# A change to a kernel

A Trainium2 kernel in Tile for eight cores. Each change is traced through the code before it is run; then its result is given, and at the end why.

## The inputs

From the reference program:

~~~python
kernel_name = 'mk_hybrid_d1_jaxref_r4_d1583c'
~~~

The reference program's inputs, by name, type and shape, before any split over the cores:

~~~text
L0_attn_a_x: bfloat16 [2, 2048, 256]
L0_attn_a_Wqkv: bfloat16 [256, 768]
L0_attn_a_bqkv: bfloat16 [768]
L0_attn_a_Wout: bfloat16 [256, 256]
L0_attn_a_bout: bfloat16 [256]
L0_attn_a_omega: bfloat16 [2, 16, 16, 32]
L0_attn_a_quad_nodes: bfloat16 [2]
L0_attn_a_quad_weights: bfloat16 [2]
L0_attn_b_Wqkv: bfloat16 [768, 256]
L0_attn_b_bqkv: bfloat16 [768]
L0_attn_b_Wo: bfloat16 [256, 256]
L0_attn_b_bo: bfloat16 [256]
L0_attn_b_wq: bfloat16 [16]
L0_attn_b_wk: bfloat16 [16]
L0_ffn_gate_w: bfloat16 [256, 8]
L0_ffn_w0: bfloat16 [256, 256]
L0_ffn_b0: bfloat16 [256]
L0_ffn_w1: bfloat16 [256, 256]
L0_ffn_b1: bfloat16 [256]
~~~

## The kernel

This version passes the check below.

~~~python
from contextlib import ExitStack
import numpy as np
from concourse import bass, mybir
from concourse.libnrt import PhysicalAddress, get_dma_mask_from_physical
from concourse.kernels.custom_comms.operand import DstId, remote_transfer
BF = mybir.dt.bfloat16
F32 = mybir.dt.float32
I32 = mybir.dt.int32
AF = mybir.ActivationFunctionType
ALU = mybir.AluOpType
AX = mybir.AxisListType
PE, ACT, DVE, POOL = (
    mybir.EngineType.PE,
    mybir.EngineType.Activation,
    mybir.EngineType.DVE,
    mybir.EngineType.Pool,
)
GROUPS = [list(range(8))]
E20 = float(np.exp(20.0))
EM20 = float(np.exp(-20.0))
OUT_BLOCKS = ((0, 1), (2,), (3,))
SAFE = 64.0
def input_shard_spec():
    return {"L0_attn_a_x": ("core_a", ("core_b", "hbm"), None)}
class K:
    def __init__(self, tc, ins, outs):
        self.tc, self.nc, self.ins, self.out = tc, tc.nc, ins, outs[0]
    def t(self, shape, dt, name, tag=None, pool=None):
        return (pool or self.cur).tile(shape, dt, name=name, tag=tag or name)
    def ps(self, shape, dt=F32, which="mm"):
        return self.pools[which].tile(shape, dt, name=which, tag=which)
    def rsqrt(self, out, src, scale=1.0, eps=None):
        nc = self.nc
        nc.scalar.activation(out, src, AF.Ln, scale=scale, bias=0.0 if eps is None else eps)
        self.last_ln = nc.scalar.activation(out, out, AF.Exp, scale=-0.5)
    def stats(self, xs, name):
        nc, n = self.nc, len(xs)
        st = self.t([128, n, 6], F32, name + "_st")
        mv = self.t([128, n, 2], F32, name + "_mv")
        rs = self.t([128, n], F32, name + "_rs")
        for i, x in enumerate(xs):
            nc.vector.bn_stats(st[:, i], x)
            nc.vector.bn_aggr(mv[:, i], st[:, i])
        if self.has_ln:
            self.rsqrt(rs[:], mv[:, :, 1], eps=self.eps5)
        else:
            nc.gpsimd.tensor_scalar(rs[:], mv[:, :, 1], 1e-5, 1.0, ALU.add, ALU.mult)
            nc.gpsimd.tensor_tensor(rs[:], rs[:], self.minus_half, ALU.pow)
        return mv, rs
    def layernorm(self, x, name):
        mv, rs = self.stats([x], name)
        h = self.t([128, 256], BF, name + "_h")
        self.nc.vector.tensor_scalar(h[:], x, mv[:, 0, 0:1], rs[:, 0:1], ALU.subtract, ALU.mult)
        return h
    def transpose_to(self, dst, srcs, copy, which="tr"):
        nc, n = self.nc, len(srcs)
        p = self.ps([128, n, 128], BF, which)
        for i, s in enumerate(srcs):
            nc.tensor.transpose(p[:, i], s, self.ident)
        return copy(dst, p[:])
    def after(self, later, earlier):
        self.tc.add_manual_dep(
            later.ins,
            earlier.ins.name,
            mybir.DependencyInfo(mybir.DependencyClass.NoSync, mybir.DependencyReason.DATA),
            reason="issue order",
        )
    def vcopy(self, dst, src):
        return self.nc.vector.tensor_copy(dst, src)
    def acopy(self, dst, src):
        return self.nc.scalar.copy(dst, src)
    def linear(self, dst, hT, w, key, o=0, res=None):
        nc, n = self.nc, dst.shape[-1]
        if key is not None:
            nc.tensor.matmul(dst, self.row0, self.bias(key, n, o), start=True, stop=False)
        if res is not None:
            nc.tensor.matmul(dst, self.ident, res, start=False, stop=False)
        for k in range(2):
            nc.tensor.matmul(dst, hT[:, k], w[:, k, o : o + n], start=key is None and k == 0, stop=k == 1)
    def exchange3(self, recv, own, sem):
        tc, cc = self.tc, self.cc
        for arm in tc.SwitchCoreId([POOL], n=128):
            p = arm.pa.phys
            tr = []
            for j in (1, 2, 3):
                d = PhysicalAddress.from_phys(p ^ j)
                mask = (0x1F << (5 * (j - 1))) & get_dma_mask_from_physical(p, p ^ j)
                assert mask.bit_count() == 5
                tr.append(
                    remote_transfer(
                        dst_ids=[DstId(rid=d.rid, pnc=d.pnc)],
                        dma_engine_mask=mask,
                        remote_sem=sem.sem,
                        src=own,
                        dst=recv[j - 1],
                    )
                )
            cc.remote_dma_fused(tr)
        cc.wait_inc(sem, 15, acquire=[r for r in recv])
    def setup(self):
        nc, ins = self.nc, self.ins
        t = self.t
        x = ins["L0_attn_a_x"]
        self.xb = t([128, 4, 256], BF, "xb")
        xr = x[:].flatten_outer_dims().rearrange("(t p) d -> p t d", p=128)
        for i in range(4):
            (nc.sync if i % 2 == 0 else nc.scalar).dma_start(self.xb[:, i], xr[:, i])
        self.has_ln = True
        nc.scalar.preload_act_table_set("natural_log_exp_and_others")
        con = t([128, 5], F32, "con", pool=self.sb)
        nc.vector.memset(con[:, 3:4], float(np.log(2.0)))
        nc.vector.memset(con[:, 4:5], -0.5)
        self.ln2, self.minus_half = con[:, 3:4], con[:, 4:5]
        nc.vector.memset(con[:, 0:1], 1e-5)
        nc.vector.memset(con[:, 1:2], 1e-6)
        nc.vector.memset(con[:, 2:3], 1.0)
        self.eps5, self.eps6, self.one = con[:, 0:1], con[:, 1:2], con[:, 2:3]
        self.expo = t([128, 2], F32, "expo")
        nc.vector.memset(self.expo[:, 0:2], 0.5)
        self.rows = t([128, 2560], BF, "rows")
        nc.vector.memset(self.rows[:], 0.0)
        cst = t([128, 384], BF, "cst")
        self.ident, self.tri, self.row0 = cst[:, :128], cst[:, 128:256], cst[:, 256:384]
        nc.gpsimd.memset(cst[:, 0:256], 1.0)
        for dst, op in ((self.ident, ALU.is_equal), (self.tri, ALU.is_ge)):
            nc.gpsimd.affine_select(
                dst, dst, pattern=[[1, 128]], compare_op=op, fill=0.0, base=0, channel_multiplier=-1
            )
        nc.vector.memset(self.row0, 0.0)
        nc.vector.memset(cst[0:1, 256:384], 1.0)
        c = np.zeros((16, 128), np.float32)
        for q in range(128):
            if q % 32 < 16:
                c[q % 16, q] = 1.0
        sel = t([16, 128], BF, "sel")
        self.sel16 = sel[:]
        p = np.arange(128)
        f = np.zeros((128, 4), np.float32)
        f[:, 0] = (p // 16) % 2 == 0
        f[:, 1] = (p // 16) % 2 == 1
        f[:, 2] = (p // 32) % 2 == 0
        f[:, 3] = (p // 32) % 2 == 1
        cf = t([128, 4], F32, "cf")
        rm = np.zeros((8, 128, 3), np.float32)
        for r in range(8):
            for j in (1, 2, 3):
                rm[r, :, j - 1] = ((r % 4) ^ j) < (r % 4)
        self.rmask = t([128, 3], F32, "rmask")
        tab = nc.inline_tensor(rm.reshape(8 * 128, 3), name="rank_tab")
        def wload(name, key, eng, o):
            w = ins[key]
            tl = t([128, 2, w.shape[1]], BF, name)
            eng.dma_start(tl[:], w[:].rearrange("(c p) o -> p c o", p=128))
            return tl
        off = 0
        self.roff = {}
        for key in ("L0_attn_a_bqkv", "L0_attn_a_bout", "L0_ffn_b0", "L0_ffn_b1", "L0_attn_b_bqkv"):
            b = ins[key]
            n = b.shape[0]
            self.roff[key] = off
            if off == 0:
                nc.scalar.dma_start(self.rows[0:1, 0:n], b[:].unsqueeze(0))
            off += n
        self.Wqkv = wload("Wqkv", "L0_attn_a_Wqkv", nc.sync, 768)
        nd = t([128, 2], BF, "nd")
        wt = t([128, 2], BF, "wt")
        nc.sync.dma_start(nd[:], ins["L0_attn_a_quad_nodes"][:].partition_broadcast(128))
        nc.sync.dma_start(wt[:], ins["L0_attn_a_quad_weights"][:].partition_broadcast(128))
        nc.sync.dma_start(cf[:], nc.inline_tensor(f, name="cst_f")[:])
        om = t([128, 2, 2, 32], BF, "om")
        for r in range(2):
            nc.sync.dma_start(
                om[:, :, r], ins["L0_attn_a_omega"][:][r].rearrange("h d m -> (h d) m").rearrange("(c p) m -> p c m", p=128)
            )
        self.Wout = wload("Wout", "L0_attn_a_Wout", nc.sync, 256)
        self.gw = wload("gw", "L0_ffn_gate_w", nc.sync, 8)
        w0 = wload("w0", "L0_ffn_w0", nc.sync, 256)
        w1 = wload("w1", "L0_ffn_w1", nc.sync, 256)
        wb = t([128, 6, 256], BF, "wb")
        nc.sync.dma_start(wb[:], ins["L0_attn_b_Wqkv"][:].rearrange("(c p) i -> p c i", p=128))
        wo = wload("wo", "L0_attn_b_Wo", nc.sync, 256)
        wqc = t([16, 2], BF, "wqc")
        wqr = t([1, 2, 16], BF, "wqr")
        for i, key in enumerate(("L0_attn_b_wq", "L0_attn_b_wk")):
            nc.sync.dma_start(wqr[:, i], ins[key][:].unsqueeze(0))
            nc.sync.dma_start(wqc[:, i : i + 1], ins[key][:].unsqueeze(1))
        for key, o in self.roff.items():
            if o:
                nc.sync.dma_start(self.rows[0:1, o : o + ins[key].shape[0]], ins[key][:].unsqueeze(0))
        nc.gpsimd.dma_start(sel[:], nc.inline_tensor(c, name="cst_sel")[:])
        pid = nc.sync.partition_id()
        nc.sync.dma_start(self.rmask[:], tab[bass.ds(pid * 128, 128), :])
        self.bo = t([128, 256], BF, "bo", pool=self.sb)
        nc.sync.dma_start(self.bo[:], ins["L0_attn_b_bo"][:].partition_broadcast(128))
        self.raw = (nd, wt, cf, om)
        self.raw_w = (w0, w1, wb, wo, wqc, wqr)
    def setup_features(self, earlier):
        nc, t = self.nc, self.t
        nd, wt, cf, om = self.raw
        sq = t([128, 2], F32, "sq")
        sqh = t([128, 2], F32, "sqh")
        first = nc.vector.tensor_scalar(sq[:], nd[:], 0.0, 2.0, ALU.max, ALU.mult)
        self.after(first, earlier)
        nc.gpsimd.tensor_tensor(sqh[:], sq[:], self.expo[:, 0:2], ALU.pow)
        self.OM = t([128, 2, 2, 2, 32], BF, "OM")
        for par in range(2):
            for r in range(2):
                nc.gpsimd.tensor_scalar(
                    self.OM[:, :, par, r], om[:, :, r], sqh[:, r : r + 1], cf[:, par : par + 1], ALU.mult, ALU.mult
                )
        fs = t([128, 4], F32, "fs")
        tmp = t([128, 2], F32, "fs_t")
        for i, src in enumerate((nd, wt)):
            nc.gpsimd.tensor_tensor(tmp[:], src[:], cf[:, 2:4], ALU.mult)
            nc.gpsimd.tensor_tensor(fs[:, i : i + 1], tmp[:, 0:1], tmp[:, 1:2], ALU.add)
        nc.gpsimd.tensor_scalar(fs[:, 2:3], fs[:, 0:1], -1.0, None, ALU.mult)
        nc.gpsimd.tensor_scalar(fs[:, 3:4], fs[:, 1:2], 0.0, 1.0 / 32.0, ALU.max, ALU.mult)
        self.neg_s, self.F = fs[:, 2:3], fs[:, 3:4]
    def setup_pads(self):
        nc, t = self.nc, self.t
        self.Va = t([128, 4, 16, 17], BF, "Va")
        nc.gpsimd.memset(self.Va[:, :, :, 16:17], 1.0)
        self.St = t([128, 4, 8, 34], BF, "St")
        nc.gpsimd.memset(self.St[:], 0.0)
        self.pads = []
        for i in range(4):
            qp = t([128, 32, 32], BF, "b_pad%d" % i)
            nc.gpsimd.memset(qp[:, 0:16, 16:32], 0.0)
            nc.gpsimd.memset(qp[:, 16:32, 16:32], 1.0)
            self.pads.append(qp)
        self.Vp = t([128, 4, 4, 16, 32], BF, "Vp", pool=self.sb)
        for j in range(4):
            nc.gpsimd.memset(self.Vp[:, j, :, :, 16:32], 1.0)
    def setup_weights(self, earlier):
        nc, t = self.nc, self.t
        w0, w1, wb, wo, wqc, wqr = self.raw_w
        self.W01T = t([128, 2, 512], BF, "W01T")
        self.WbT = t([128, 2, 768], BF, "WbT")
        self.WoT = t([128, 2, 256], BF, "WoT")
        self.turns = []
        for k in range(2):
            ks = slice(128 * k, 128 * k + 128)
            self.turns += [
                (
                    self.W01T[:, k].rearrange("p (n q) -> p n q", q=128),
                    [w0[:, 0, ks], w0[:, 1, ks], w1[:, 0, ks], w1[:, 1, ks]],
                    lambda d, s: nc.scalar.mul(d, s, 0.5),
                ),
                (self.WbT[:, k].rearrange("p (n q) -> p n q", q=128), [wb[:, c, ks] for c in range(6)], self.acopy),
                (self.WoT[:, k].rearrange("p (n q) -> p n q", q=128), [wo[:, 0, ks], wo[:, 1, ks]], self.acopy),
            ]
        b0 = self.roff["L0_ffn_b0"]
        halved = nc.vector.tensor_scalar(self.rows[:, b0 : b0 + 512], self.rows[:, b0 : b0 + 512], 0.5, None, ALU.mult)
        self.after(halved, earlier)
        wq = self.ps([128, 2], F32, "ev")
        nc.tensor.matmul(wq[:], self.sel16, wqc[:], start=True, stop=True)
        wqs = t([128, 2], F32, "wqs")
        nc.vector.tensor_copy(wqs[:], wq[:])
        self.wqk = t([128, 1], F32, "wqk")
        nc.gpsimd.tensor_tensor(self.wqk[:], wqs[:, 0:1], wqs[:, 1:2], ALU.mult)
        pr = t([1, 16], F32, "wpr")
        self.after(nc.vector.tensor_tensor(pr[:], wqr[:, 0], wqr[:, 1], ALU.mult), earlier)
        mxw = t([1, 1], F32, "wmx")
        nc.vector.reduce_max(mxw[:], pr[:], axis=AX.X, apply_absolute_value=True)
        self.flag = t([1, 1], I32, "wflag")
        nc.vector.tensor_scalar(self.flag[:], mxw[:], SAFE / 16.0, None, ALU.is_gt)
    def bias(self, key, n=None, o=0):
        off = self.roff[key] + o
        return self.rows[:, off : off + n]
    def sum_squares(self, ss, qk, n, pool):
        nc = self.nc
        sqr = self.t([128, 512], F32, "sqr%d" % n)
        nc.scalar.activation(sqr[:], qk, AF.Square)
        nc.vector.reduce_sum(ss, sqr[:].rearrange("p (h d) -> p h d", d=16), axis=AX.X)
    def stage_a_qkv(self):
        nc, t = self.nc, self.t
        qkT = t([128, 4, 512], BF, "qkT")
        hTs, qks = [], []
        st = t([128, 4, 6], F32, "ln1_st")
        mv = t([128, 4, 2], F32, "ln1_mv")
        for i in range(4):
            nc.vector.bn_stats(st[:, i], self.xb[:, i])
            nc.vector.bn_aggr(mv[:, i], st[:, i])
        rs = t([128, 4], F32, "ln1_rs")
        self.rsqrt(rs[:], mv[:, :, 1], eps=self.eps5)
        for i in range(4):
            h = t([128, 256], BF, "ln1h%d" % i)
            applied = nc.vector.tensor_scalar(
                h[:], self.xb[:, i], mv[:, i, 0:1], rs[:, i : i + 1], ALU.subtract, ALU.mult
            )
            hT = t([128, 2, 128], BF, "a_hT%d" % i)
            self.transpose_to(hT[:], [h[:, 0:128], h[:, 128:256]], self.acopy if i % 2 else self.vcopy)
            hTs.append(hT)
        self.setup_features(applied)
        self.setup_pads()
        for pair in range(2):
            ss = t([128, 2, 32], F32, "a_ss%d" % pair)
            for n in range(2):
                i = 2 * pair + n
                qk = self.ps([128, 512])
                self.linear(qk[:], hTs[i], self.Wqkv, "L0_attn_a_bqkv")
                self.sum_squares(ss[:, n], qk[:], i % 2, i % 2)
                qks.append(qk)
            nc.vector.tensor_scalar(ss[:], ss[:], 1e-24, None, ALU.max)
            rn = t([128, 2, 32], F32, "a_rn%d" % pair)
            self.rsqrt(rn[:], ss[:])
            for n in range(2):
                i = 2 * pair + n
                qn = t([128, 512], BF, "a_qn%d" % i)
                nc.vector.tensor_tensor(
                    qn[:].rearrange("p (h d) -> p h d", d=16),
                    qks[i][:].rearrange("p (h d) -> p h d", d=16),
                    rn[:, n].unsqueeze(2).to_broadcast([128, 32, 16]),
                    ALU.mult,
                )
                self.transpose_to(
                    qkT[:, :, 128 * i : 128 * i + 128],
                    [qn[:, 128 * c : 128 * c + 128] for c in range(4)],
                    self.vcopy if i % 2 else self.acopy,
                )
        cur, self.cur = self.cur, self.sb
        self.setup_weights(applied)
        self.cur = cur
        for i in range(4):
            v = self.ps([128, 256], F32, "ev")
            self.linear(v[:], hTs[i], self.Wqkv, "L0_attn_a_bqkv", 512)
            nc.scalar.copy(self.Va[:, i, :, 0:16], v[:].rearrange("p (h d) -> p h d", d=16))
        self.qkT = qkT
    def stage_a_features(self):
        nc, t, qkT = self.nc, self.t, self.qkT
        self.phiQ = [t([128, 512], BF, "phiQ%d" % p) for p in range(8)]
        self.phiK = [t([128, 512], BF, "phiK%d" % p) for p in range(8)]
        phiKt = t([128, 8, 4, 128], BF, "phiKt")
        def feature(which, p):
            c, j = p // 4, p % 4
            rows = slice(32 * j, 32 * j + 32)
            pr = self.ps([128, 512])
            nc.tensor.matmul(
                pr[:],
                self.OM[rows, c].rearrange("p a r m -> p (a r m)"),
                qkT[rows, 2 * which + c],
                start=True,
                stop=True,
                tile_position=(32 * j, 0),
            )
            e = t([128, 512], BF, "a_e%d" % (p % 4))
            nc.scalar.activation(e[:], pr[:], AF.Exp, bias=self.neg_s)
            if which == 0:
                clip = nc.vector.tensor_scalar(e[:], e[:], E20, EM20, ALU.min, ALU.max)
                eng = nc.gpsimd if p % 2 == 0 else nc.vector
                eng.tensor_scalar(self.phiQ[p][:], e[:], self.F, 1.0, ALU.mult, ALU.mult)
            else:
                nc.vector.tensor_scalar(self.phiK[p][:], e[:], E20, EM20, ALU.min, ALU.max)
                self.transpose_to(
                    phiKt[:, p],
                    [self.phiK[p][:, 128 * i : 128 * i + 128] for i in range(4)],
                    self.acopy if p % 4 == 3 else self.vcopy,
                )
                clip = None
            return clip
        return feature, phiKt
    def stage_a_keys(self):
        self.feature, phiKt = self.stage_a_features()
        for p in range(8):
            self.feature(1, p)
        self.add_prefix = self.states(phiKt)
    def stage_a_queries(self):
        for p in range(8):
            last = self.feature(0, p)
        for i, hh in ((0, 0), (1, 0), (0, 1), (1, 1), (2, 0), (2, 1), (3, 0), (3, 1)):
            for par in range(2):
                self.diagonal(i, hh, par)
            if self.turns and i < 3:
                self.transpose_to(*self.turns.pop(0))
            if (i, hh) == (1, 0):
                self.add_prefix(last)
            if hh == 1 and i > 0:
                self.context(i - 1)
        self.context(3)
    def diagonal(self, i, hh, par):
        nc = self.nc
        tok = slice(128 * i, 128 * i + 128)
        rows = slice(64 * par, 64 * par + 64)
        sp = self.ps([128, 4, 128], F32, "st")
        for q in range(4):
            p = 4 * hh + q
            nc.tensor.matmul(
                sp[:, q],
                self.phiK[p][rows, tok],
                self.phiQ[p][rows, tok],
                start=True,
                stop=True,
                tile_position=(64 * par, 0),
                skip_group_check=True,
            )
        quad = 2 * hh + par
        dst = self.sT[i][:, 4 * quad : 4 * quad + 4]
        if par == 0:
            nc.vector.tensor_tensor(dst, sp[:], self.tri.unsqueeze(1).to_broadcast([128, 4, 128]), ALU.mult)
        else:
            nc.scalar.copy(dst, sp[:])
            nc.gpsimd.affine_select(
                dst, dst, pattern=[[0, 4], [1, 128]], compare_op=ALU.is_ge, fill=0.0, base=0, channel_multiplier=-1
            )
    def context(self, i):
        nc, t = self.nc, self.t
        tok = slice(128 * i, 128 * i + 128)
        cx = self.ps([128, 16, 17], F32, "cx")
        for h in range(16):
            p, par = h // 2, h % 2
            slot = 4 * (2 * (p // 4) + par) + p % 4
            nc.tensor.matmul(cx[:, h], self.sT[i][:, slot], self.Va[:, i, h], start=h == 0, stop=False, skip_group_check=True)
        for p in range(8):
            nc.tensor.matmul(
                cx[:, 2 * p : 2 * p + 2].rearrange("p a d -> p (a d)"),
                self.phiQ[p][:, tok],
                self.St[:, i, p],
                start=False,
                stop=True,
                skip_group_check=True,
            )
        dn = t([128, 16], F32, "a_dn%d" % i)
        nc.vector.tensor_scalar(dn[:], cx[:, :, 16], 1e-6, None, ALU.max)
        nc.vector.reciprocal(dn[:], dn[:])
        z = t([128, 256], BF, "a_z%d" % i)
        nc.vector.tensor_tensor(
            z[:].rearrange("p (h d) -> p h d", d=16),
            cx[:, :, 0:16],
            dn[:].unsqueeze(2).to_broadcast([128, 16, 16]),
            ALU.mult,
        )
        zT = t([128, 2, 128], BF, "a_zT%d" % i)
        self.transpose_to(zT[:], [z[:, 0:128], z[:, 128:256]], self.acopy)
        o = self.ps([128, 256], F32, "o")
        self.linear(o[:], zT, self.Wout, "L0_attn_a_bout", res=self.xb[:, i])
        nc.scalar.copy(self.x1[:, i], o[:])
        return o
    def states(self, phiKt):
        nc, t = self.nc, self.t
        Sc = t([128, 4, 8, 17], F32, "Sc")
        for i in range(4):
            sp = self.ps([128, 8, 34], F32, "ev")
            for p in range(8):
                nc.tensor.matmul(
                    sp[:, p],
                    phiKt[:, p, i],
                    self.Va[:, i, 2 * p : 2 * p + 2].rearrange("p a d -> p (a d)"),
                    start=p == 0,
                    stop=True,
                    skip_group_check=True,
                )
            for par in range(2):
                rows = slice(64 * par, 64 * par + 64)
                dst, src = Sc[rows, i], sp[rows, :, 17 * par : 17 * par + 17]
                if i == 0:
                    nc.vector.tensor_copy(dst, src)
                else:
                    nc.vector.tensor_tensor(dst, src, Sc[rows, i - 1], ALU.add)
        rec = self.rec
        self.exchange3([rec[:, j] for j in range(3)], Sc[:, 3].rearrange("p a d -> p (a d)"), self.cc.sems[0])
        def add_prefix(earlier):
            base = t([128, 136], F32, "st_base")
            first = nc.vector.tensor_scalar(base[:], rec[:, 0], self.rmask[:, 0:1], None, ALU.mult)
            self.after(first, earlier)
            for j in (1, 2):
                nc.vector.scalar_tensor_tensor(base[:], rec[:, j], self.rmask[:, j : j + 1], base[:], ALU.mult, ALU.add)
            b3 = base[:].rearrange("p (a d) -> p a d", d=17)
            for i in range(4):
                for par in range(2):
                    rows = slice(64 * par, 64 * par + 64)
                    dst = self.St[rows, i, :, 17 * par : 17 * par + 17]
                    if i == 0:
                        nc.vector.tensor_copy(dst, b3[rows])
                    else:
                        nc.vector.tensor_tensor(dst, Sc[rows, i - 1], b3[rows], ALU.add)
        return add_prefix
    def ffn_turn(self, h, name, copy):
        hT = self.t([128, 2, 128], BF, name + "_hT")
        self.transpose_to(hT[:], [h[:, 0:128], h[:, 128:256]], copy)
        return hT
    def ffn_in(self, hT, name):
        nc, t = self.nc, self.t
        lg = self.ps([128, 8], F32, "ev")
        for k in range(2):
            nc.tensor.matmul(lg[:], hT[:, k], self.gw[:, k], start=k == 0, stop=k == 1)
        f = self.ps([128, 512], F32, "f")
        self.linear(f[:, 0:256], hT, self.W01T, "L0_ffn_b0")
        yield
        self.linear(f[:, 256:512], hT, self.W01T, "L0_ffn_b0", 256)
        ls = t([128, 8], F32, name + "_ls")
        nc.vector.tensor_copy(ls[:], lg[:])
        mx = t([128, 2], F32, name + "_mx")
        e = t([128, 8], F32, name + "_e")
        sm = t([128, 1], F32, name + "_sm")
        gt = t([128, 8], F32, name + "_gt")
        ct = t([128, 2], F32, name + "_ct")
        g = t([128, 3], F32, name + "_g")
        nc.vector.reduce_max(mx[:, 0:1], ls[:], axis=AX.X)
        nc.vector.tensor_scalar(mx[:, 1:2], mx[:, 0:1], -1.0, None, ALU.mult)
        nc.scalar.activation(e[:], ls[:], AF.Exp, bias=mx[:, 1:2], accum_out=sm[:])
        th = t([128, 512], F32, name + "_th")
        if self.has_ln:
            nc.scalar.activation(th[:], f[:], AF.Exp, scale=-2.0)
            nc.scalar.activation(th[:], th[:], AF.Ln, bias=self.one)
            nc.scalar.activation(th[:], th[:], AF.Exp, scale=-1.0, bias=self.ln2)
        else:
            nc.scalar.activation(th[:], f[:], AF.Tanh)
        nc.vector.tensor_scalar(gt[:], ls[:], ls[:, 1:2], None, ALU.is_gt)
        nc.vector.reduce_sum(ct[:, 0:1], gt[:], axis=AX.X)
        nc.vector.scalar_tensor_tensor(ct[:, 1:2], ls[:, 0:1], ls[:, 1:2], ct[:, 0:1], ALU.is_equal, ALU.add)
        nc.vector.reciprocal(sm[:], sm[:])
        nc.vector.scalar_tensor_tensor(g[:, 0:1], ls[:, 0:1], mx[:, 0:1], sm[:], ALU.is_ge, ALU.mult)
        nc.vector.scalar_tensor_tensor(g[:, 2:3], ct[:, 1:2], 1.0, sm[:], ALU.is_equal, ALU.mult)
        nc.vector.tensor_tensor(g[:, 1:2], g[:, 2:3], e[:, 1:2], ALU.mult)
        yield th, f, g
    def ffn_out(self, x, out, name, state):
        nc, t = self.nc, self.t
        th, f, g = state
        if self.has_ln:
            nc.vector.tensor_tensor(th[:], th[:], f[:], ALU.mult)
        else:
            nc.vector.scalar_tensor_tensor(th[:], th[:], 1.0, f[:], ALU.add, ALU.mult)
        y = t([128, 256], F32, name + "_y")
        nc.vector.scalar_tensor_tensor(y[:], th[:, 0:256], g[:, 0:1], x, ALU.mult, ALU.add)
        nc.vector.scalar_tensor_tensor(out, th[:, 256:512], g[:, 1:2], y[:], ALU.mult, ALU.add)
    def qkv_in(self, i):
        nc, t = self.nc, self.t
        h = self.layernorm(self.x2[:, i], "ln3%d" % i)
        hT = t([128, 2, 128], BF, "b_hT%d" % i)
        self.transpose_to(hT[:], [h[:, 0:128], h[:, 128:256]], self.acopy)
        qk = self.ps([128, 512])
        self.linear(qk[:], hT, self.WbT, "L0_attn_b_bqkv")
        ss = t([128, 32], F32, "b_ss%d" % i)
        self.sum_squares(ss[:], qk[:], i % 2, i % 2)
        v = self.ps([128, 256], F32, "ev")
        self.linear(v[:], hT, self.WbT, "L0_attn_b_bqkv", 512)
        vc = self.Vc[:, 0, i // 2, i % 2]
        nc.scalar.copy(vc, v[:])
        nc.gpsimd.tensor_copy(self.Vp[:, 0, i, :, 0:16], vc.rearrange("p (h d) -> p h d", d=16))
        return qk, ss
    def qkv_out(self, i, state):
        nc, t = self.nc, self.t
        qk, ss = state
        rn = t([128, 32], F32, "b_rn%d" % i)
        self.rsqrt(rn[:], ss[:], scale=1.0 / 16.0, eps=self.eps6)
        qp = self.pads[i]
        for h in (slice(16, 32), slice(0, 16)) if i == 3 else (slice(0, 32),):
            nc.vector.tensor_tensor(
                qp[:, h, 0:16],
                qk[:].rearrange("p (h d) -> p h d", d=16)[:, h],
                rn[:, h].unsqueeze(2).to_broadcast([128, h.stop - h.start, 16]),
                ALU.mult,
            )
        flat = qp[:].rearrange("p h d -> p (h d)")
        self.transpose_to(
            self.KT[:, 0, i // 2, :, 128 * (i % 2) : 128 * (i % 2) + 128],
            [flat[:, 512 + 128 * g : 640 + 128 * g] for g in range(4)],
            self.vcopy if i % 2 else self.acopy,
            "tk",
        )
        self.turned = self.transpose_to(
            self.QT[:, :, 128 * i : 128 * i + 128],
            [flat[:, 128 * g : 128 * g + 128] for g in range(4)],
            lambda d, s: nc.scalar.activation(d, s, AF.Copy, scale=self.wqk[:]),
            "tk",
        )
    def share_kv(self, half):
        self.exchange3([self.KV[:, j, half] for j in (1, 2, 3)], self.KV[:, 0, half], self.cc.sems[1 + half])
    def true_max(self):
        nc, tc, t = self.nc, self.tc, self.t
        rv = nc.values_load(self.flag[0:1, 0:1], min_val=0, max_val=1)
        with tc.If(rv > 0):
            with tc.For_i(0, 512, 128) as tok:
                q = t([128, 4, 128], BF, "m_q")
                nc.vector.tensor_copy(q[:], self.QT[:, :, bass.ds(tok, 128)])
                mxs = t([128, 16, 32], BF, "m_pad")
                nc.vector.memset(mxs[:], 0.0)
                mf = t([128, 16, 4], F32, "m_f")
                for h in range(16):
                    g, j = h // 4, h % 4
                    rows = slice(32 * j, 32 * j + 32)
                    for s in range(4):
                        sp = self.ps([128, 512])
                        nc.tensor.matmul(
                            sp[:].rearrange("p (a n) -> p a n", a=2),
                            q[rows, g],
                            self.KT[rows, s, :, g],
                            start=True,
                            stop=True,
                            tile_position=(32 * j, 0),
                        )
                        nc.vector.reduce_max(mf[:, h, s : s + 1], sp[:], axis=AX.X, negate=True)
                nc.vector.tensor_reduce(mxs[:, :, 16], mf[:], axis=AX.X, op=ALU.min)
                mT = self.ps([128, 4, 128], BF, "tr")
                flat = mxs[:].rearrange("p h d -> p (h d)")
                for g in range(4):
                    nc.tensor.transpose(mT[:, g], flat[:, 128 * g : 128 * g + 128], self.ident)
                nc.vector.tensor_tensor(self.QT[:, :, bass.ds(tok, 128)], q[:], mT[:], ALU.add)
    def attention(self):
        nc, tc, t = self.nc, self.tc, self.t
        half_first = [(1, 0), (2, 0), (3, 0), (1, 1), (2, 1), (3, 1)]
        own = list(range(4))
        theirs = [4 * c + 2 * h + w for c, h in half_first for w in range(2)]
        plan = [(0, own, [(0, 256), (256, 256)]), (1, theirs, [(0, 256), (256, 128), (384, 128)])]
        flat = []
        first, last = set(), {}
        for phase, kbs, blocks in plan:
            for q0, qn in blocks:
                m = 512 // qn
                for gp in range(2):
                    items = [
                        (phase, q0, qn, tuple(kbs[i : i + m]), 2 * gp + gg, j)
                        for i in range(0, len(kbs), m)
                        for gg in range(2)
                        for j in range(4)
                    ]
                    first.update(items[:4])
                    last[items[-1]] = (phase, q0, qn, gp)
                    flat += items
        zb = {}
        self.zs = t([128, 4, 512], BF, "zs")
        zo = t([128, 4, 512], F32, "zo")
        chunks = [flat[i : i + 3] for i in range(0, len(flat), 3)]
        S, P, side, last_score = {}, {}, [], [None]
        def scores(u):
            sp = self.sp.tile([128, 3, 512], F32, name="sc", tag="sc")
            S[u] = sp
            for kk in range(4):
                for b, (phase, q0, qn, kbs, g, j) in enumerate(chunks[u]):
                    if kk >= len(kbs):
                        continue
                    kb = kbs[kk]
                    rows = slice(32 * j, 32 * j + 32)
                    last_score[0] = nc.tensor.matmul(
                        sp[:, b, qn * kk : qn * kk + qn],
                        self.KT[rows, kb // 4, kb % 4 // 2, g, 128 * (kb % 2) : 128 * (kb % 2) + 128],
                        self.QT[rows, g, q0 : q0 + qn],
                        start=True,
                        stop=True,
                        tile_position=(32 * j, 0),
                        skip_group_check=True,
                    )
        def expo(u):
            n = len(chunks[u])
            p = self.pbuf.tile([128, 3, 512], BF, name="pe", tag="pe")
            P[u] = p
            nc.scalar.activation(p[:, 0:n], S[u][:, 0:n], AF.Exp)
        def pv(u):
            p = P[u]
            for kk in range(4):
                for b, it in enumerate(chunks[u]):
                    phase, q0, qn, kbs, g, j = it
                    if kk >= len(kbs):
                        continue
                    key, gg = (phase, q0, g // 2), g % 2
                    if key not in zb:
                        if len(zb) % 2 and len(zb) < 6:
                            zb[key] = self.mi.tile([128, 2, qn], F32, name="zacc2", tag="mi")
                        else:
                            zb[key] = self.zp.tile([128, 2, qn], F32, name="zacc", tag="zacc")
                    kb = kbs[kk]
                    mm = nc.tensor.matmul(
                        zb[key][32 * j : 32 * j + 32, gg],
                        self.Vp[:, kb // 4, kb % 4, 4 * g + j],
                        p[:, b, qn * kk : qn * kk + qn],
                        start=it in first and kk == 0,
                        stop=kk == len(kbs) - 1,
                        tile_position=(0, 32 * j),
                        skip_group_check=True,
                    )
                    if kk == 0 and b == 0:
                        self.after(mm, last_score[0])
            for it in chunks[u]:
                if it not in last:
                    continue
                phase, q0, qn, gp = last[it]
                z = zb[(phase, q0, gp)]
                sums = zo[:, 2 * gp : 2 * gp + 2, q0 : q0 + qn]
                if phase == 0:
                    copied = nc.vector.tensor_copy(sums, z[:])
                    if (q0, gp) == (256, 0):
                        for c in (1, 2, 3):
                            ex = nc.vector.tensor_copy(
                                self.Vp[:, c, :, :, 0:16].rearrange("p (a t) h d -> p a t h d", a=2),
                                self.Vc[:, c].rearrange("p a t (h d) -> p a t h d", d=16),
                            )
                            self.after(ex, copied)
                else:
                    nc.vector.tensor_tensor(self.zs[:, 2 * gp : 2 * gp + 2, q0 : q0 + qn], z[:], sums, ALU.add)
                    if gp == 1 and q0 < 384:
                        side.append(self.epilogue(0 if q0 == 0 else 1))
        for i in range(4):
            nc.gpsimd.tensor_tensor(self.x2[:, i], self.x2[:, i], self.bo[:], ALU.add)
        N = len(chunks)
        scores(0)
        scores(1)
        for u in range(N):
            expo(u)
            if u + 2 < N:
                scores(u + 2)
            if u % 2 == 1 or u == N - 1:
                for w in range(u - u % 2, u + 1):
                    pv(w)
            if side and next(side[0], 0) == 0:
                side.pop(0)
        for g in side:
            for _ in g:
                pass
    def epilogue(self, block):
        nc, t = self.nc, self.t
        tiles = OUT_BLOCKS[block]
        x3 = t([128, len(tiles), 256], F32, "x3")
        xo = t([128, len(tiles), 256], BF, "xo%d" % block)
        def one(n, i):
            zt = self.ps([128, 16, 32], BF, "tr")
            for g in range(4):
                nc.tensor.transpose(
                    zt[:, 4 * g : 4 * g + 4].rearrange("p h d -> p (h d)"),
                    self.zs[:, g, 128 * i : 128 * i + 128],
                    self.ident,
                )
            rc = t([128, 16], F32, "e_rc%d" % n)
            nc.vector.reciprocal(rc[:], zt[:, :, 16])
            zn = t([128, 256], BF, "e_zn%d" % n)
            nc.vector.tensor_tensor(
                zn[:].rearrange("p (h d) -> p h d", d=16),
                zt[:, :, 0:16],
                rc[:].unsqueeze(2).to_broadcast([128, 16, 16]),
                ALU.mult,
            )
            yield
            zT = t([128, 2, 128], BF, "e_zT%d" % n)
            self.transpose_to(zT[:], [zn[:, 0:128], zn[:, 128:256]], self.vcopy)
            yield
            o = self.ps([128, 256], F32, "ev")
            self.linear(o[:], zT, self.WoT, None)
            nc.vector.tensor_tensor(x3[:, n], o[:], self.x2[:, i], ALU.add)
            h = self.layernorm(x3[:, n], "f2%d_ln" % i)
            yield
            hT = self.ffn_turn(h, "f2%d" % i, self.vcopy)
            yield
            steps = self.ffn_in(hT, "f2%d" % i)
            next(steps)
            yield
            state = next(steps)
            self.ffn_out(x3[:, n], xo[:, n], "f2%d" % i, state)
        gens = [one(n, i) for n, i in enumerate(tiles)]
        if block < len(OUT_BLOCKS) - 1:
            for g in gens:
                yield from g
                yield
        else:
            while gens:
                gens = [g for g in gens if next(g, 0) is None]
        self.send_out(block, xo)
    def send_out(self, block, xo):
        nc, tc = self.nc, self.tc
        tiles = OUT_BLOCKS[block]
        ev, cc, recv = self.ev[block], self.cc, self.cc.sems[3 + block]
        inc = cc.remote_dma_broadcast_einops(
            ev[:].rearrange("p r t d -> p r (t d)"),
            xo[:].rearrange("p t d -> p (t d)"),
            remote_sem=recv,
            repeat="R p f -> S p R f",
        )
        cc.wait_inc(recv, inc, acquire=[ev[:]])
        dst = self.out[:].flatten_outer_dims().rearrange("(r t p) d -> t p r d", r=8, t=4)
        for n, i in enumerate(tiles):
            nc.sync.dma_start(dst[i], ev[:, :, n])
def kernel(tc, ins, outs):
    k = K(tc, ins, outs)
    with tc.sbuf_pool(name="sb", bufs=1) as sb:
        k.sb = k.cur = sb
        k.KV = k.t([128, 4, 2, 1536], BF, "KV")
        k.KT = k.KV[:, :, :, 0:1024].rearrange("p s a (g n) -> p s a g n", g=4)
        k.Vc = k.KV[:, :, :, 1024:1536].rearrange("p s a (t d) -> p s a t d", t=2)
        k.rec = k.t([128, 3, 136], F32, "st_rec")
        k.ev = [k.t([128, 8, len(b), 256], BF, "ev%d" % n) for n, b in enumerate(OUT_BLOCKS)]
        shared = [k.KV[:, 1:4], k.rec[:]] + [e[:] for e in k.ev]
        with tc.collective(replica_groups=GROUPS, shared_outs=shared, sems=3 + len(OUT_BLOCKS)) as cc:
            k.cc = cc
            with ExitStack() as stack:
                run(k, tc, sb, stack)
def pools(k, tc, stack, **bufs):
    k.pools = {n: stack.enter_context(tc.psum_pool(name=n, bufs=b, reuse_waits="tile")) for n, b in bufs.items()}
def run(k, tc, sb, stack):
    k.x1 = k.t([128, 4, 256], F32, "x1")
    k.x2 = k.t([128, 4, 256], F32, "x2")
    k.QT = k.t([128, 4, 512], BF, "QT")
    k.setup()
    with tc.sbuf_pool(name="sa", bufs=1) as sa:
        k.cur = sa
        k.sT = [k.t([128, 16, 128], BF, "sT%d" % i) for i in range(4)]
        with ExitStack() as st:
            pools(k, tc, st, mm=4, tr=2, ev=2)
            k.stage_a_qkv()
        with ExitStack() as st:
            pools(k, tc, st, mm=3, tr=3, ev=2)
            k.stage_a_keys()
        with ExitStack() as st:
            pools(k, tc, st, st=2, mm=2, cx=2, tr=1, o=1)
            k.stage_a_queries()
        with ExitStack() as st:
            pools(k, tc, st, tr=1, ev=1, f=2, mm=2, tk=2)
            ffn, qkv = {}, {}
            for step in range(7):
                if step < 4:
                    name = "f1%d" % step
                    hT = k.ffn_turn(k.layernorm(k.x1[:, step], name + "_ln"), name, k.acopy)
                    *_, ffn[step] = k.ffn_in(hT, name)
                if 0 <= step - 1 < 4:
                    i = step - 1
                    k.ffn_out(k.x1[:, i], k.x2[:, i], "f1%d" % i, ffn[i])
                if 0 <= step - 2 < 4:
                    qkv[step - 2] = k.qkv_in(step - 2)
                if 0 <= step - 3 < 4:
                    k.qkv_out(step - 3, qkv[step - 3])
                if step == 5:
                    k.share_kv(0)
            k.cur = sb
            k.share_kv(1)
            k.has_ln = False
            k.after(tc.nc.scalar.preload_act_table_set("exp_and_others"), k.last_ln)
            k.true_max()
    at = stack.enter_context(tc.sbuf_pool(name="at", bufs=1))
    k.cur = at
    with tc.psum_pool(name="sc", bufs=2, reuse_waits="tile") as sp, tc.psum_pool(
        name="z", bufs=1, reuse_waits="tile"
    ) as zp, tc.psum_pool(name="mi", bufs=1, reuse_waits="tile") as mi, tc.sbuf_pool(name="pb", bufs=4) as pbuf:
        k.sp, k.zp, k.mi, k.pbuf = sp, zp, mi, pbuf
        k.pools = dict.fromkeys(("f", "mm", "tr", "ev"), OneTag(mi))
        k.attention()
    with ExitStack() as st:
        pools(k, tc, st, f=2, mm=2, tr=2, ev=2)
        for _ in k.epilogue(len(OUT_BLOCKS) - 1):
            pass
class OneTag:
    def __init__(self, pool):
        self.pool = pool
    def tile(self, shape, dt, name, tag):
        return self.pool.tile(shape, dt, name=name, tag="mi")
~~~

## The check

Each version is built for the chip and then run in the instruction-level simulator with its race detector on. The run must end, and the outputs must be finite and agree with the reference within bounds. A version can fail by a data race, a semaphore race, a deadlock, NaN or inf, wrong values, a read of memory that it has not written, or a refusal by the build. The simulator fills memory that was never written with NaN and refuses most reads of bytes that still belong to an earlier tile. Tile gives a tile its slot at its first write; tiles of one tag take their slots in the order in which the code first writes them, while other ready work may be reordered; a deadlock over slots is found when the kernel is built.

## Change 1, to the kernel above

~~~diff
--- before.py
+++ after.py
@@ -478,17 +478,10 @@
         hT = self.t([128, 2, 128], BF, name + "_hT")
         self.transpose_to(hT[:], [h[:, 0:128], h[:, 128:256]], copy)
         return hT
-    def ffn_in(self, hT, name):
-        nc, t = self.nc, self.t
-        lg = self.ps([128, 8], F32, "ev")
-        for k in range(2):
-            nc.tensor.matmul(lg[:], hT[:, k], self.gw[:, k], start=k == 0, stop=k == 1)
-        f = self.ps([128, 512], F32, "f")
-        self.linear(f[:, 0:256], hT, self.W01T, "L0_ffn_b0")
-        yield
-        self.linear(f[:, 256:512], hT, self.W01T, "L0_ffn_b0", 256)
+    def gate(self, lg, name):
+        nc, t = self.nc, self.t
         ls = t([128, 8], F32, name + "_ls")
-        nc.vector.tensor_copy(ls[:], lg[:])
+        nc.vector.tensor_copy(ls[:], lg)
         mx = t([128, 2], F32, name + "_mx")
         e = t([128, 8], F32, name + "_e")
         sm = t([128, 1], F32, name + "_sm")
@@ -498,13 +491,6 @@
         nc.vector.reduce_max(mx[:, 0:1], ls[:], axis=AX.X)
         nc.vector.tensor_scalar(mx[:, 1:2], mx[:, 0:1], -1.0, None, ALU.mult)
         nc.scalar.activation(e[:], ls[:], AF.Exp, bias=mx[:, 1:2], accum_out=sm[:])
-        th = t([128, 512], F32, name + "_th")
-        if self.has_ln:
-            nc.scalar.activation(th[:], f[:], AF.Exp, scale=-2.0)
-            nc.scalar.activation(th[:], th[:], AF.Ln, bias=self.one)
-            nc.scalar.activation(th[:], th[:], AF.Exp, scale=-1.0, bias=self.ln2)
-        else:
-            nc.scalar.activation(th[:], f[:], AF.Tanh)
         nc.vector.tensor_scalar(gt[:], ls[:], ls[:, 1:2], None, ALU.is_gt)
         nc.vector.reduce_sum(ct[:, 0:1], gt[:], axis=AX.X)
         nc.vector.scalar_tensor_tensor(ct[:, 1:2], ls[:, 0:1], ls[:, 1:2], ct[:, 0:1], ALU.is_equal, ALU.add)
@@ -512,17 +498,56 @@
         nc.vector.scalar_tensor_tensor(g[:, 0:1], ls[:, 0:1], mx[:, 0:1], sm[:], ALU.is_ge, ALU.mult)
         nc.vector.scalar_tensor_tensor(g[:, 2:3], ct[:, 1:2], 1.0, sm[:], ALU.is_equal, ALU.mult)
         nc.vector.tensor_tensor(g[:, 1:2], g[:, 2:3], e[:, 1:2], ALU.mult)
-        yield th, f, g
+        return g
+    def silu(self, f, name):
+        nc = self.nc
+        th = self.t(f.shape, F32, name)
+        if self.has_ln:
+            nc.scalar.activation(th[:], f, AF.Exp, scale=-2.0)
+            nc.scalar.activation(th[:], th[:], AF.Ln, bias=self.one)
+            nc.scalar.activation(th[:], th[:], AF.Exp, scale=-1.0, bias=self.ln2)
+        else:
+            nc.scalar.activation(th[:], f, AF.Tanh)
+        def times():
+            if self.has_ln:
+                nc.vector.tensor_tensor(th[:], th[:], f, ALU.mult)
+            else:
+                nc.vector.scalar_tensor_tensor(th[:], th[:], 1.0, f, ALU.add, ALU.mult)
+            return th
+        return times
+    def logits(self, dst, hT):
+        for k in range(2):
+            self.nc.tensor.matmul(dst, hT[:, k], self.gw[:, k], start=k == 0, stop=k == 1)
+    def ffn_in(self, hT, name):
+        lg = self.ps([128, 8], F32, "ev")
+        self.logits(lg[:], hT)
+        f = self.ps([128, 512], F32, "f")
+        self.linear(f[:], hT, self.W01T, "L0_ffn_b0")
+        g = self.gate(lg[:], name)
+        return self.silu(f[:], name + "_th"), g
     def ffn_out(self, x, out, name, state):
         nc, t = self.nc, self.t
-        th, f, g = state
-        if self.has_ln:
-            nc.vector.tensor_tensor(th[:], th[:], f[:], ALU.mult)
-        else:
-            nc.vector.scalar_tensor_tensor(th[:], th[:], 1.0, f[:], ALU.add, ALU.mult)
+        silu, g = state
+        th = silu()
         y = t([128, 256], F32, name + "_y")
         nc.vector.scalar_tensor_tensor(y[:], th[:, 0:256], g[:, 0:1], x, ALU.mult, ALU.add)
         nc.vector.scalar_tensor_tensor(out, th[:, 256:512], g[:, 1:2], y[:], ALU.mult, ALU.add)
+    def ffn_by_halves(self, hT, x, out, name):
+        nc, t = self.nc, self.t
+        y = t([128, 256], F32, name + "_y")
+        for e in range(2):
+            f = self.ps([128, 264], F32, "f")
+            if e == 0:
+                self.logits(f[:, 256:264], hT)
+            self.linear(f[:, 0:256], hT, self.W01T, "L0_ffn_b0", 256 * e)
+            if e == 0:
+                g = self.gate(f[:, 256:264], name)
+            th = self.silu(f[:, 0:256], name + "_th%d" % e)()
+            nc.vector.scalar_tensor_tensor(
+                (y[:], out)[e], th[:], g[:, e : e + 1], (x, y[:])[e], ALU.mult, ALU.add
+            )
+            if e == 0:
+                yield
     def qkv_in(self, i):
         nc, t = self.nc, self.t
         h = self.layernorm(self.x2[:, i], "ln3%d" % i)
@@ -654,13 +679,10 @@
                         continue
                     key, gg = (phase, q0, g // 2), g % 2
                     if key not in zb:
-                        if len(zb) % 2 and len(zb) < 6:
-                            zb[key] = self.mi.tile([128, 2, qn], F32, name="zacc2", tag="mi")
-                        else:
-                            zb[key] = self.zp.tile([128, 2, qn], F32, name="zacc", tag="zacc")
+                        zb[key] = self.zp.tile([128, 512], F32, name="zacc", tag="zacc")
                     kb = kbs[kk]
                     mm = nc.tensor.matmul(
-                        zb[key][32 * j : 32 * j + 32, gg],
+                        zb[key][32 * j : 32 * j + 32, qn * gg : qn * gg + qn],
                         self.Vp[:, kb // 4, kb % 4, 4 * g + j],
                         p[:, b, qn * kk : qn * kk + qn],
                         start=it in first and kk == 0,
@@ -674,10 +696,10 @@
                 if it not in last:
                     continue
                 phase, q0, qn, gp = last[it]
-                z = zb[(phase, q0, gp)]
+                z = zb[(phase, q0, gp)][:, 0 : 2 * qn].rearrange("p (g n) -> p g n", g=2)
                 sums = zo[:, 2 * gp : 2 * gp + 2, q0 : q0 + qn]
                 if phase == 0:
-                    copied = nc.vector.tensor_copy(sums, z[:])
+                    copied = nc.vector.tensor_copy(sums, z)
                     if (q0, gp) == (256, 0):
                         for c in (1, 2, 3):
                             ex = nc.vector.tensor_copy(
@@ -686,12 +708,13 @@
                             )
                             self.after(ex, copied)
                 else:
-                    nc.vector.tensor_tensor(self.zs[:, 2 * gp : 2 * gp + 2, q0 : q0 + qn], z[:], sums, ALU.add)
+                    nc.vector.tensor_tensor(self.zs[:, 2 * gp : 2 * gp + 2, q0 : q0 + qn], z, sums, ALU.add)
                     if gp == 1 and q0 < 384:
                         side.append(self.epilogue(0 if q0 == 0 else 1))
         for i in range(4):
             nc.gpsimd.tensor_tensor(self.x2[:, i], self.x2[:, i], self.bo[:], ALU.add)
         N = len(chunks)
+        fill = self.mi.tile([128, 512], F32, name="fill", tag="mi")
         scores(0)
         scores(1)
         for u in range(N):
@@ -701,6 +724,13 @@
             if u % 2 == 1 or u == N - 1:
                 for w in range(u - u % 2, u + 1):
                     pv(w)
+                phase, q0, qn, kbs, g, j = chunks[u][-1]
+                for _ in range(2):
+                    if qn == 256:
+                        nc.tensor.matmul(fill[:], self.ident, self.QT[:, 0], start=True, stop=True)
+                    else:
+                        pad = zb[phase, q0, g // 2][:, 2 * qn : 512]
+                        nc.tensor.matmul(pad, self.ident, self.QT[:, 0, 2 * qn : 512], start=False, stop=True, skip_group_check=True)
             if side and next(side[0], 0) == 0:
                 side.pop(0)
         for g in side:
@@ -739,19 +769,16 @@
             yield
             hT = self.ffn_turn(h, "f2%d" % i, self.vcopy)
             yield
-            steps = self.ffn_in(hT, "f2%d" % i)
-            next(steps)
-            yield
-            state = next(steps)
-            self.ffn_out(x3[:, n], xo[:, n], "f2%d" % i, state)
+            yield from self.ffn_by_halves(hT, x3[:, n], xo[:, n], "f2%d" % i)
         gens = [one(n, i) for n, i in enumerate(tiles)]
-        if block < len(OUT_BLOCKS) - 1:
-            for g in gens:
-                yield from g
+        while gens:
+            for g in list(gens):
+                if next(g, 0) == 0:
+                    gens.remove(g)
+                if block < len(OUT_BLOCKS) - 1:
+                    yield
+            if len(tiles) == 1:
                 yield
-        else:
-            while gens:
-                gens = [g for g in gens if next(g, 0) is None]
         self.send_out(block, xo)
     def send_out(self, block, xo):
         nc, tc = self.nc, self.tc
@@ -807,7 +834,7 @@
                 if step < 4:
                     name = "f1%d" % step
                     hT = k.ffn_turn(k.layernorm(k.x1[:, step], name + "_ln"), name, k.acopy)
-                    *_, ffn[step] = k.ffn_in(hT, name)
+                    ffn[step] = k.ffn_in(hT, name)
                 if 0 <= step - 1 < 4:
                     i = step - 1
                     k.ffn_out(k.x1[:, i], k.x2[:, i], "f1%d" % i, ffn[i])
~~~

### Trace

1. Hunks in order.
 - `ffn_in` is split into `gate`, `silu` and `logits`. Stage one still uses tag `ev` for `lg` and one `f` tile of 512 columns.
 - `ffn_by_halves` takes two `f` tiles [128,264], with the logits in columns 256:264 of the first.
 - Attention accumulators all become `self.zp.tile([128, 512], ...)`, tag `zacc`, one buffer. `mi` is no longer used for them.
 - Evacuation reads `[:, 0 : 2 * qn]`.
 - A `fill` tile in `mi` is added.
 - After each pair of `pv` calls come two dummy matmuls, into `fill` when qn is 256, otherwise into columns `2 * qn : 512` of the live accumulator with `start=False`.
 - The epilogue generators of a block become round-robin.
 - The caller of `ffn_in` takes a plain return value.

2. PSUM space in attention: `sc` is [128,3,512] F32, 3 banks × 2 = 6; `zp` 1; `mi` 1. The total is 8. `zacc` [128,512] F32 is 2048 bytes, exactly one bank. A half tile `f` is 264 × 4 = 1056 bytes, also within a bank.

3. `ffn_by_halves`: do the logits survive the bias matmul's `start=True`? The logits group closes at k=1, then `linear` opens on columns 0:256. By the Trainium skill's PSUM page, `first_mm` clears bits over the bank, not data, and nothing adds to the logits afterwards. `gate` copies 256:264 out, and both `th` passes read 0:256 before the `yield`. The values match the old formula: e=0 gives y = th·g0 + x, e=1 gives out = th·g1 + y.

4. Names and operands. `self.t(f.shape, ...)` receives [128,512] or [128,256]. The `_th0`, `_th1` tags total the same 2048 bytes as the old `_th`. `gate` creates `g` before its use in both halves. ScalarE and VectorE read PSUM legally, and each VectorE instruction has only one PSUM tensor.

5. Round-robin on a single `mi` slot: does a PSUM tile live across a yield? In `one`, `zt` is consumed by reciprocal and multiply before the first yield; the `zT` transpose is copied before the second; `o` is read by the add before the third; `ffn_turn` copies at once; `f` for e=0 is finished before its yield and e=1 runs to the end. None spans a yield. `e_rc`, `e_zn` and `e_zT` carry n; the FFN names carry i. `next(g, 0) == 0` is false for a yielded None and true at exhaustion.

6. Item counts. Phase 0: 4 keys × 16 = 64. Phase 1 with qn=256: 2 × 48, giving items 64..159. qn=128: 4 keys × 24, giving 160..255. With chunks of 3, N = 86. New keys begin at items 16, 32, 48, 64, 112, 160, 184, 208 and 232.

7. Slot deadlock on `zacc`? Chunk 5 holds items 15, 16, 17. At kk=0 item 16 first writes the second accumulator, while item 15's kk=1 matmul and the `copied` evacuation come later in the code. The new tile must await those. They depend on P, Vp and the old tile, never on the new one, and the manual edge points only to an earlier score. Other ready work may be reordered past the blocked write, so the old tile can be drained. No cycle forms there. The same shape occurs at item 184 in chunk 61 (183, 184, 185).

8. `fill`: the first write is at u=1, start=True, so no old bits matter. It is written while the last item has qn=256. Chunk 51 ends at item 155; chunk 53 is (159, 160, 161) and ends with qn=128, so the last fill is at u=51. Epilogue 0 is appended inside `pv(53)` and takes `mi` only afterwards. `ident` and `QT` live in `sb`, are BF, and were written earlier.

9. The pad at u=53. `chunks[53][-1]` is item 161, key (1, 256, 0). `pad` is columns 256:512, `start=False`, over all 128 partitions. Which written-bits does it meet? The key's starting items are 160..163, j = 0..3. Each has output `[32 * j : 32 * j + 32]` and clears the bank bits of only its own quadrant. Chunk 53 contains items 160 and 161 only; j=2 and j=3 are in chunk 54, run by `pv(54)` at u=55.

10. State of quadrants 2 and 3 at that moment. The previous owner of the bank is key (1, 0, 1), with qn=256 and gg=1 writing columns 256:512 in every quadrant, so its bits there are set. Evacuation by VectorE changes no bit. By the skill's PSUM page, a matmul without `first_mm` accumulates where the bit is set. The first pad matmul therefore adds the identity product to the old tile's sums in partitions 64:128, columns 256:512. Nothing of the new tile has written those bytes: a read of another tile's data.

11. Does another line clear them first? `start=it in first and kk == 0` is the only source of clears on this bank; `fill` is in another bank. Moving the pads ahead of item 160 would make all four quadrants stale. Moving items 162 and 163 ahead of both pads would cure it, but nothing requires that: they need chunk 54's exponentials, which come later in the code than the operands the pads use.

12. Repeats: chunks 61 (183, 184, 185), 69 (207, 208, 209) and 77 (231, 232, 233) are all odd and each ends at j=1 of a new key. There the old bits come from the previous pads themselves. Every qn=128 key start shows the same half-cleared bank.

13. Do values suffer? Evacuation takes `0 : 2 * qn` = 0:256, and pads touch 256:512. The later starts of j=2 and j=3 precede the gg=1 items of their quadrants. Pad contents are never read by another engine, so numerical outputs stay correct. At u=85 the pad comes after the final evacuation on the same tile, a same-bank pair of two engines that Tile serializes.

14. Weighing. Slot order, halves, round-robin and fill close. The remaining fault is the accumulation at u=53 over bytes belonging to the earlier `zacc` tile. It is harmless to the outputs, but a simulator that follows written-bits and refuses reads of an earlier tile's bytes should stop there. The uncertainty is whether an accumulate counts as such a read; the Trainium skill does not say. The forecast is a stale read, with a pass as the alternative.

Verdict before the run: it reads memory that it has not written, or goes out of bounds (chance of passing: 42 in 100).

### Result

The version read memory that it had not written, or went out of bounds.

~~~text
concourse.bass_interp.WorkerFailure: Worker process crashed during simulation: 1 (exit code 1), 2 (exit code 1), 3 (exit code 1), 4 (exit code 1), 5 (exit code 1), 6 (exit code 1), 7 (exit code 1), 8 (exit code 1)
Worker 1 raised RuntimeError: Attempt to read data for psum tensor zacc_2854 (id: 240) accessed memory that's potentially conflicting with
- zacc_2580 (line 682, id: 223)
(The other workers' errors are in this exception's `raised`, and on stderr.)
~~~

## Trying a fix

Steps 9 and 10 found this: the pad's accumulate reads as `zacc_2854` bytes still belonging to `zacc_2580`, whose creation is line 682. A repair must confine each pad to opened quadrants; this keeps every pad and covers step 12's repeats.

~~~diff
--- before.py
+++ after.py
@@ -730,6 +730,7 @@
                         nc.tensor.matmul(fill[:], self.ident, self.QT[:, 0], start=True, stop=True)
                     else:
-                        pad = zb[phase, q0, g // 2][:, 2 * qn : 512]
-                        nc.tensor.matmul(pad, self.ident, self.QT[:, 0, 2 * qn : 512], start=False, stop=True, skip_group_check=True)
+                        opened = 32 * (j + 1) if chunks[u][-1] in first else 128
+                        pad = zb[phase, q0, g // 2][0:opened, 2 * qn : 512]
+                        nc.tensor.matmul(pad, self.ident[:, 0:opened], self.QT[:, 0, 2 * qn : 512], start=False, stop=True, skip_group_check=True)
             if side and next(side[0], 0) == 0:
                 side.pop(0)
~~~

At u = 53, 61, 69 and 77 the last item has j=1, so the pad covers partitions 0:64, whose bits the two starts cleared. By the next pad all four quadrants are open. PSUM space is unchanged. The remaining risk is a later fault in the interleaved epilogue that this one hid. A pass is likelier. Chance of passing: 77 in 100.

The patched version passed the check.

The patch cures the fault: the pads at those four chunks stop touching quadrants that the new tile has not opened, and the check passes (the patched version was not run on a chip). Eight pad matmuls give up partitions 64:128; the rest of the change stays. The try's "must" was too strong: confining the pads is one repair, and by step 11 placing the starts of all four quadrants ahead of the pads would be another.

## Why change 1 failed

The rule is on the Trainium skill's PSUM page: `first_mm` clears written-bits over the bank, but only in the quadrants that the matmul writes, and a matmul without it adds wherever a bit is still set. Before the change each accumulating matmul in a `zacc` tile kept to the one quadrant that its own item's j had opened, so none could add to an earlier tile's sums.

On a chip the same addition would happen, but evacuation takes columns 0:256 and nothing reads the pad columns. By the code and that page, only the checker objects (not run).

The trace in hindsight. The forecast was right, and steps 9 to 11 decided it. The key starts in chunks 61, 69 and 77 recount correctly; whether they would be reported too is not known, since the failing run stopped at its first report and the patched version narrows all four.

The result settles step 14's open doubt: the simulator does treat an accumulating matmul as a read of an earlier tile's bytes. It also shows that the build found no slot deadlock, as step 7 expected. The trace named no second fault, and the patched version's pass shows none behind the first.

To carry over. When a dummy or filler matmul with `start=False` is put into a reused PSUM slot, check for every quadrant and column it covers that a `start=True` of the same tile has already cleared the bits, or that the same tile has already written the bytes, including at the chunk where a new tile begins midway.
